# A change to a kernel

A Trainium2 kernel in Tile for eight cores. Each change is traced through the code before it is run; then its result is given, and at the end why.

## The reference

~~~python
import numpy as np
import jax
import jax.numpy as jnp
def _softmax(x, axis=-1):
    return jax.nn.softmax(x, axis=axis)
def _gelu(x):
    return jax.nn.gelu(x, approximate=True)
def _silu(x):
    return jax.nn.silu(x)
def _sigmoid(x):
    return jax.nn.sigmoid(x)
def _layernorm(x, axis=-1, eps=1e-5):
    m = jnp.mean(x, axis=axis, keepdims=True)
    v = jnp.var(x, axis=axis, keepdims=True)
    return (x - m) / jnp.sqrt(v + eps)
def _scatter_add(tgt, idx, src, axis=0):
    return tgt.at[idx].add(src)
def _segment_sum(src, seg, n):
    return jax.ops.segment_sum(src, seg, n)
kernel_name = 'mk_conv_preact_d1_conv_nhwc256_26b083'
def setup_float32(seed: int = 0):
    np.random.seed(seed)
    _w = jnp.asarray
    def _rec_inputs():
        import jax
        import jax.numpy as jnp
        _gk = jax.random.key(0)
        x = -0.0003957 + 1 * jax.random.normal(jax.random.fold_in(_gk, 1), (16, 56, 56, 256), jnp.float32)
        return x
    x = _rec_inputs()
    def _L0_conv_setup():
        import jax, jax.numpy as jnp
        import numpy as np
        def _threshold(w):
            return 0.7 * jnp.mean(jnp.abs(w))
        def _compute_alpha(w):
            t = _threshold(w)
            kept = jnp.where(w > t, w, 0.0) + jnp.where(w < -t, w, 0.0)
            kept_abs = jnp.abs(kept)
            n = jnp.sum((kept_abs > 0).astype(w.dtype))
            return jnp.sum(kept_abs) / n
        def _ternary(w):
            t = _threshold(w)
            return jnp.sign(jnp.sign(w + t) + jnp.sign(w - t))
        key = jax.random.key(0)
        k1, k2 = jax.random.split(key)
        x = jax.random.normal(k1, (16, 56, 56, 256), dtype=jnp.float32)
        W = jax.random.normal(k2, (3, 3, 256, 256), dtype=jnp.float32) * 0.02
        b = jnp.zeros((256,), dtype=jnp.float32)
        return {'x': x, 'W': W, 'b': b}
    _L0_conv_all = _L0_conv_setup()
    _L0_conv_in = {k: v for k, v in _L0_conv_all.items() if k in ('W', 'b', )}
    del _L0_conv_all
    return {
        "x": x,
        "L0_conv_W": _L0_conv_in["W"],
        "L0_conv_b": _L0_conv_in["b"],
    }
def reference_float32(x, L0_conv_W, L0_conv_b):
    import jax
    import jax.numpy as jnp
    def _L0_conv_ref(x, W, b):
        import jax, jax.numpy as jnp
        import numpy as np
        def _threshold(w):
            return 0.7 * jnp.mean(jnp.abs(w))
        def _compute_alpha(w):
            t = _threshold(w)
            kept = jnp.where(w > t, w, 0.0) + jnp.where(w < -t, w, 0.0)
            kept_abs = jnp.abs(kept)
            n = jnp.sum((kept_abs > 0).astype(w.dtype))
            return jnp.sum(kept_abs) / n
        def _ternary(w):
            t = _threshold(w)
            return jnp.sign(jnp.sign(w + t) + jnp.sign(w - t))
        alpha = _compute_alpha(W)
        w_q = alpha * _ternary(W)
        y = jax.lax.conv_general_dilated(x, w_q, window_strides=(1, 1), padding='SAME', dimension_numbers=('NHWC', 'HWIO', 'NHWC'))
        return jax.nn.relu(y + b)
    def _gn(v, G=32, eps=1e-5):
        B_, H_, W_, C_ = v.shape
        g = v.reshape(B_, H_, W_, G, C_ // G)
        m = jnp.mean(g, axis=(1, 2, 4), keepdims=True)
        s = jnp.var(g, axis=(1, 2, 4), keepdims=True)
        return ((g - m) / jnp.sqrt(s + eps)).reshape(v.shape)
    def _ln_c(v, eps=1e-6):
        m = jnp.mean(v, axis=-1, keepdims=True)
        s = jnp.var(v, axis=-1, keepdims=True)
        return (v - m) / jnp.sqrt(s + eps)
    def _ln_t(v, eps=1e-5):
        m = jnp.mean(v, axis=-1, keepdims=True)
        s = jnp.var(v, axis=-1, keepdims=True)
        return (v - m) / jnp.sqrt(s + eps)
    def _to_tokens(v):
        B_, H_, W_, C_ = v.shape
        return v.reshape(B_, H_ * W_, C_)
    def _from_tokens(t, like):
        return t.reshape(like.shape)
    x = x + _L0_conv_ref(_gn(x), L0_conv_W, L0_conv_b)
    return x
_drawn_inputs = setup_float32
def setup_float32(seed=0):
    import zlib
    import numpy as np
    out = dict(_drawn_inputs(seed))
    spreads = {'L0_conv_b': (0.0, 0.1)}
    factors = {}
    for name, (base, spread) in spreads.items():
        noise = np.random.default_rng([zlib.crc32(name.encode()), seed]).standard_normal(out[name].shape)
        drawn = base * np.exp(spread * noise) if base else spread * noise
        out[name] = jnp.asarray(drawn.astype(out[name].dtype))
    for name, factor in factors.items():
        out[name] = (out[name] * factor).astype(out[name].dtype)
    return out
def setup_inputs():
    return {k: jnp.asarray(v).astype(jnp.bfloat16) for k, v in setup_float32(0).items()}
def reference(**inputs):
    out = reference_float32(**{k: v.astype(jnp.float32) for k, v in inputs.items()})
    return jax.tree.map(lambda v: v.astype(jnp.bfloat16), out)
~~~

## The kernel

This version passes the check below.

~~~python
from concourse import bass, mybir
from concourse.libnrt import PhysicalAddress, get_dma_mask_from_physical, logical_to_physical_core_id
BF = mybir.dt.bfloat16
F32 = mybir.dt.float32
ALU = mybir.AluOpType
ACTF = mybir.ActivationFunctionType
AX = mybir.AxisListType
D = 6
LA = 2
NR = 24
HD = (NR - 1) % D
IMG = 1568
CR = 2
WARM = 5
SPLIT = (21, 22)
def input_shard_spec():
    return {"x": (("core_a", "core_b", "hbm"), None, None, None)}
def _phys(base, k, arm):
    return logical_to_physical_core_id(base + k, arm.node_id_4, trn_type="TRN2")
def kernel(tc, ins, outs):
    nc = tc.nc
    x, w, b, out = ins["x"], ins["L0_conv_W"], ins["L0_conv_b"], outs[0]
    pid = nc.sync.partition_id()
    pin = tc.keep_in_program_order
    xf = x.rearrange("b h (w t) c -> (b h w) (t c)", t=2)
    of = out.rearrange("b h (w t) c -> (b h w) (t c)", t=2).rearrange("(s i q) f -> s i q f", s=8, i=2)
    wf = w.rearrange("a b (k p) c -> k p (a b) c", p=128)
    with (
        tc.sbuf_pool(name="big", bufs=1) as big,
        tc.sbuf_pool(name="tmp", bufs=2) as tmp,
        tc.psum_pool(name="pa", bufs=2) as pa,
        tc.psum_pool(name="pb", bufs=2) as pb,
        tc.psum_pool(name="pt", bufs=3) as pt,
        tc.psum_pool(name="pm", bufs=1) as pm,
    ):
        xn = big.tile([128, 2, 12, 516], BF, name="xn")
        xl = big.tile([128, 516], BF, name="xl")
        h = big.tile([128, 2, 4, IMG], BF, name="h")
        V = big.tile([128, 2, 2, 4, 58 * 28], BF, name="V")
        VL = big.tile([128, 8, 3, 64], BF, name="VL")
        wr = big.tile([128, 2, 9, 256], BF, name="wr")
        T = big.tile([128, 2, 3, 3, 256], BF, name="T")
        U12 = big.tile([128, 2, 3, 2, 256], BF, name="U12")
        bb = big.tile([128, 256], BF, name="bb")
        B = big.tile([128, 256], F32, name="B")
        ident = big.tile([128, 128], BF, name="ident")
        identf = big.tile([128, 128], F32, name="identf")
        onesb = big.tile([128, 1], BF, name="onesb")
        onesf = big.tile([128, 128], F32, name="onesf")
        gm = big.tile([128, 128], F32, name="gm")
        recv = [big.tile([128, 7, 512], BF, name=f"recv{d}") for d in range(D)]
        recvl = big.tile([64, 7, 512], BF, name="recvl")
        xh = big.tile([128, 2, 128], BF, name="xh")
        first = big.tile([128, 64], BF, name="first")
        def load(i, t0, n):
            q0 = i * IMG + t0 * 128
            nc.sync.dma_start(out=xn[:, i, t0:t0 + n, 2:514], in_=xf[q0:q0 + n * 128, :].rearrange("(t p) f -> p t f", p=128))
        def load_left(i):
            nc.sync.dma_start(out=xl[32 * i:32 * i + 32, 2:514], in_=xf[i * IMG + 1536:(i + 1) * IMG, :])
        warm = big.tile([128, 512], BF, name="warm")
        nc.vector.memset(warm[:], 0.0)
        nc.vector.memset(xl[:], 0.0)
        load(0, 0, 2)
        for k in range(2):
            nc.sync.dma_start(out=wr[:, k], in_=wf[k])
        load(0, 2, 2)
        load(0, 4, 2)
        load_left(0)
        load(0, 6, 2)
        load(0, 8, 2)
        load(0, 10, 1)
        load(0, 11, 1)
        nc.sync.dma_start(out=bb[:], in_=b[None, :].to_broadcast([128, 256]))
        for par in range(2):
            nc.sync.dma_start_transpose(out=h[:, 1, par::2, :], in_=xf[IMG:2 * IMG, par * 256:par * 256 + 256])
        load(1, 0, 6)
        load(1, 6, 5)
        halves = xn[:, 1, 11, 2:514].rearrange("p (h t c) -> p h t c", h=2, t=2)
        H0 = 11 * 128
        for u in range(2):
            rows = xf[IMG + H0 + 64 * u:IMG + H0 + 64 * u + 64, :].rearrange("p (t s c) -> s p t c", t=2, s=2)
            for s in range(2):
                nc.sync.dma_start(out=halves[64 * s:64 * s + 64, u], in_=rows[s])
        for i in range(2):
            rows = xf[i * IMG + 1536:(i + 1) * IMG, :].rearrange("p (t s c) -> s p t c", t=2, s=2)
            for s in range(2):
                nc.sync.dma_start(out=xh[64 * s + 32 * i:64 * s + 32 * i + 32], in_=rows[s])
        epst = big.tile([128, 1], F32, name="epst")
        nc.vector.memset(epst[:], 1e-5)
        nc.vector.memset(onesf[:], 1.0)
        nc.vector.memset(onesb[:], 1.0)
        tiny = big.tile([128, 1], F32, name="tiny")
        nc.scalar.activation(tiny[:], epst[:], ACTF.Sqrt)
        wu = pa.tile([128, 2, 256], F32, name="A")
        def keep_warm(n):
            for _ in range(n):
                pin(nc.tensor.matmul(wu[:].rearrange("p a c -> p (a c)"), lhsT=warm[:, 0:128], rhs=warm[:], start=True, stop=True))
        keep_warm(WARM)
        wps = pb.tile([128, 4], F32, name="Bp")
        misc = pm.tile([128, 512], F32, name="misc")
        gram, aps = misc[:, 0:258], misc[:, 260:265]
        cnt = pa.tile([128, 2, 256], F32, name="A")
        nps = cnt[:, 0, 0:1]
        def fill(n):
            for _ in range(n):
                pin(nc.tensor.matmul(cnt[:, 1], lhsT=warm[:, 0:128], rhs=warm[:, 0:256], start=False, stop=True, skip_group_check=True))
        mps = [misc[:, 272 + 4 * i:276 + 4 * i] for i in range(2)]
        nc.gpsimd.memset(ident[:], 1.0)
        nc.gpsimd.affine_select(out=ident[:], in_=ident[:], compare_op=ALU.is_equal, fill=0.0, base=0, pattern=[[-1, 128]], channel_multiplier=1)
        nc.gpsimd.memset(identf[:], 1.0)
        nc.gpsimd.affine_select(out=identf[:], in_=identf[:], compare_op=ALU.is_equal, fill=0.0, base=0, pattern=[[-1, 128]], channel_multiplier=1)
        nc.gpsimd.memset(gm[:], -1.0 / (8 * 3136))
        nc.gpsimd.affine_select(out=gm[:], in_=gm[:], compare_op=ALU.is_ge, fill=0.0, base=0, pattern=[[-8, 16], [0, 8]], channel_multiplier=1)
        nc.gpsimd.affine_select(out=gm[:], in_=gm[:], compare_op=ALU.is_ge, fill=0.0, base=7, pattern=[[8, 16], [0, 8]], channel_multiplier=-1)
        nc.gpsimd.memset(xl[:, 0:2], 1.0)
        nc.gpsimd.memset(xl[:, 514:516], 1.0)
        nc.gpsimd.memset(xn[:, 0, :, 0:2], 1.0)
        nc.gpsimd.memset(xn[:, 0, :, 514:516], 1.0)
        Vp = V[:].rearrange("p i k j f -> p (i k j) f")
        nc.gpsimd.memset(Vp[:, 0:8, 0:28], 0.0)
        nc.gpsimd.memset(Vp[:, 0:8, 57 * 28:58 * 28], 0.0)
        ws = big.tile([128, 4], F32, name="ws")
        aw = V[:, 1].rearrange("p k j f -> p (k j f)")[:, 0:4608].rearrange("p (k f) -> p k f", k=2)
        a4 = aw.rearrange("p k (d e c) -> p (k d) e c", e=3, c=256)
        junk = big.tile([128, 1568], BF, name="junk")
        wk = [wr[:, k].rearrange("p a c -> p (a c)") for k in range(2)]
        cut = (1792, 1344)
        nth = big.tile([128, 1], F32, name="nth")
        acc = big.tile([128, 5], F32, name="acc")
        def sgn(k, eng, r):
            pin(eng.tensor_scalar(T[:, k].rearrange("p d e c -> p (d e) c")[:, r], wr[:, k, r], 0.0, 0.5, op0=ALU.is_ge, op1=ALU.subtract))
        tp1 = pt.tile([128, 4, 256], BF, name="tp")
        def weights():
            i16 = mybir.dt.int16
            for k in range(2):
                c = cut[k]
                pin(nc.scalar.activation(aw[:, k, 0:c], wk[k][:, 0:c], ACTF.Abs, accum_out=ws[:, k:k + 1]))
                if k == 0:
                    sgn(0, nc.vector, slice(0, 9))
                pin(nc.vector.tensor_reduce(ws[:, 2 + k:3 + k], wk[k][:, c:2304], axis=AX.X, op=ALU.add, apply_absolute_value=True))
                pin(nc.vector.tensor_scalar(aw[:, k, c:2304].bitcast(i16), wk[k][:, c:2304].bitcast(i16), 0x7FFF, None, op0=ALU.bitwise_and))
            keep_warm(11)
            grams(2)
            pin(nc.tensor.matmul(wps[:], lhsT=onesf[:], rhs=ws[:], start=True, stop=True))
            sgn(1, nc.vector, slice(0, 6))
            grams(3)
            transposes(0, 2, 1, True, tp1)
            pin(nc.vector.tensor_reduce(tot[:], wps[:], axis=AX.X, op=ALU.add))
            pin(nc.vector.tensor_scalar(th[:], tot[:], 0.7 / 589824.0, None, op0=ALU.mult))
            pin(nc.vector.tensor_scalar(nth[:], tot[:], -0.7 / 589824.0, None, op0=ALU.mult))
        th = big.tile([128, 1], F32, name="th")
        tot = big.tile([128, 1], F32, name="tot")
        T4 = T[:].rearrange("p k d e c -> p (k d) e c")
        U4 = U12[:].rearrange("p k d e c -> p (k d) e c")
        a5 = aw.rearrange("p k (d e c) -> p (k d) e c", e=3, c=256)
        scratch = V[:, 1].rearrange("p k j f -> p (k j f)")
        g02 = scratch[:, 4608:7680].rearrange("p (a e c) -> p a e c", e=2, c=256)
        g1 = scratch[:, 7680:9216].rearrange("p (a c) -> p a c", c=256)
        s02 = scratch[:, 9216:10752].rearrange("p (a c) -> p a c", c=256)
        even = slice(0, 3, 2)
        def mask02():
            pin(nc.vector.tensor_scalar(g1, a5[:, :, 1], th[:, 0:1], None, op0=ALU.is_ge))
            pin(nc.vector.tensor_scalar(g02, a5[:, :, even], th[:, 0:1], None, op0=ALU.is_ge))
        def ternary(e, c=slice(0, 6)):
            pin(nc.vector.tensor_tensor(T4[:, c, e], g02[:, c, e // 2], T4[:, c, e], ALU.mult))
        def ternary1(c):
            pin(nc.gpsimd.tensor_tensor(T4[:, c, 1], g1[:, c], T4[:, c, 1], ALU.mult))
        def ssum(c, eng):
            pin(eng.tensor_tensor(s02[:, c], T4[:, c, 0], T4[:, c, 2], ALU.add))
        def count(e):
            mk = (g02[:, :, e // 2] if e != 1 else g1).rearrange("p a (b c) -> p a b c", c=128)
            for n in range(12):
                pin(nc.tensor.matmul(nps, lhsT=mk[:, n // 2, n % 2], rhs=onesb[:], start=(e == 0 and n == 0), stop=(e == 1 and n == 11), skip_group_check=True))
        def kept_sum(n, c0, c1):
            a = aw.rearrange("p k f -> p (k f)")
            dst = U12[:].rearrange("p k d e c -> p (k d e c)") if n == 0 else junk
            pin(nc.scalar.activation(dst[:, 0:c1 - c0], a[:, c0:c1], ACTF.Relu, bias=nth[:, 0:1], accum_out=acc[:, 1 + n:2 + n]))
        def usum(j, c):
            pin(nc.vector.tensor_tensor(U4[:, c, j], s02[:, c], T4[:, c, 1], (ALU.add, ALU.subtract)[j]))
        def rhs_of(j, k, dy):
            if j == 0:
                return T[:, k, dy, 0]
            if j == 3:
                return T[:, k, dy, 2]
            return U12[:, k, dy, j - 1]
        sums = big.tile([128, 2, 2], F32, name="sums")
        sqs = big.tile([128, 2, 4], F32, name="sqs")
        SC = [big.tile([128, 4], F32, name=f"SC{i}") for i in range(2)]
        def nat(i, t):
            if t < 12:
                return xn[:, i, t, 2:514], slice(0, 128), ident[:], 128
            return xl[:, 2:514], slice(0, 128), ident[:, 0:32], 32
        def grams(t):
            src, K, _, _ = nat(0, t)
            for par in range(2):
                for k in range(2):
                    s = src[:, par * 256 + k * 128:par * 256 + k * 128 + 128]
                    first, last = (t == 0 and par == 0), (t == 11 and par == 1)
                    one, g = 257 * k, 1 + 128 * k
                    if par == k:
                        wide = xn[:, 0, t] if t < 12 else xl
                        pin(nc.tensor.matmul(gram[:, 129 * k:129 * k + 129], lhsT=s, rhs=wide[:, 1 + 385 * k:130 + 385 * k], start=first and k == 0, stop=last, skip_group_check=True))
                        continue
                    pin(nc.tensor.matmul(gram[:, g:g + 128], lhsT=s, rhs=s, start=False, stop=last, skip_group_check=True))
                    pin(nc.tensor.matmul(gram[:, one:one + 1], lhsT=s, rhs=onesb[K, :], start=False, stop=last, skip_group_check=True))
        def transposes(i, t0, n, pinned=False, tp=None, at=0):
            if tp is None:
                tp = pt.tile([128, 4, 256], BF, name="tp")
            for tt in range(n):
                src, K, idm, wd = nat(i, t0 + tt)
                for par in range(2):
                    for k in range(2):
                        s = src[:, par * 256 + k * 128:par * 256 + k * 128 + 128]
                        tr = nc.tensor.transpose(tp[:, 2 * k + par, at + tt * 128:at + tt * 128 + wd], s, idm)
                        if pinned:
                            pin(tr)
            return tp, slice(t0 * 128, t0 * 128 + n * wd), n * wd
        def evac_raw(i, got):
            tp, f, wd = got
            pin(nc.scalar.copy(h[:, i, :, f], tp[:, :, 0:wd]))
        def evac_norm(i, got):
            tp, f, wd = got
            for k in range(2):
                pin(nc.scalar.activation(h[:, i, 2 * k:2 * k + 2, f], tp[:, 2 * k:2 * k + 2, 0:wd], ACTF.Identity, scale=SC[i][:, k:k + 1], bias=SC[i][:, 2 + k:3 + k]))
        own_pairs = big.tile([128, 2, 784], F32, name="pairs")
        def pairs(k, g):
            if k:
                return own_pairs[:, g]
            return wr[:, g].rearrange("p a c -> p (a c)").bitcast(F32)[:, 0:784]
        def pool_sum(k, g):
            f = slice(784 * g, 784 * g + 784)
            pin(nc.gpsimd.tensor_tensor(pairs(k, g), h[:, 1, 2 * k, f], h[:, 1, 2 * k + 1, f], ALU.add))
        def pair_moment(k, g):
            pin(nc.scalar.activation(junk[:, 0:784], pairs(k, g), ACTF.Copy, accum_out=sums[:, k, g:g + 1]))
        def square_moment(n):
            k, g = divmod(n, 4)
            src = h[:, 1, 2 * k + g // 2, 784 * (g % 2):784 * (g % 2) + 784]
            pin(nc.scalar.activation(junk[:, 0:784], src, ACTF.Square, accum_out=sqs[:, k, g:g + 1]))
        def stats(i, part=None):
            P = pin
            sc = SC[i]
            if part in (None, 0):
                st = st_t[i]
                if i == 0:
                    P(nc.vector.tensor_copy(st[:, 0:2], gram[:, 0:258:257]))
                    for k in range(2):
                        jk = tmp.tile([128, 128], F32, name="jk")
                        P(nc.vector.scalar_tensor_tensor(out=jk[:], in0=gram[:, 1 + k * 128:129 + k * 128], scalar=1.0, in1=identf[:], op0=ALU.mult, op1=ALU.mult, accum_out=st[:, 2 + k:3 + k]))
                else:
                    P(nc.vector.tensor_reduce(st[:, 0:2], sums[:], axis=AX.X, op=ALU.add))
                    P(nc.vector.tensor_reduce(st[:, 2:4], sqs[:], axis=AX.X, op=ALU.add))
            if part == (5 if i == 0 else 4):
                st = st_t[i]
                P(nc.tensor.matmul(mps[i], lhsT=gm[:], rhs=st[:], start=False, stop=True, skip_group_check=True))
            if part in (None, 1):
                mv = mv_t[i]
                for k in range(2):
                    m = mps[i]
                    P(nc.vector.tensor_scalar(sc[:, k:k + 1], m[:, k:k + 1], m[:, k:k + 1], m[:, 2 + k:3 + k], op0=ALU.mult, op1=ALU.add))
                P(nc.vector.tensor_copy(mv[:], mps[i]))
                P(nc.scalar.activation(sc[:, 0:2], sc[:, 0:2], ACTF.Sqrt, scale=-1.0, bias=epst[:]))
            if part in (None, 2):
                mv = mv_t[i]
                P(nc.vector.reciprocal(sc[:, 0:2], sc[:, 0:2]))
                if i == 1:
                    P(nc.vector.tensor_scalar(sc[:, 0:2], sc[:, 0:2], al[:, 0:1], None, op0=ALU.mult))
                if i == 0:
                    alpha(0)
                    scale_head((0,))
                P(nc.vector.tensor_tensor(sc[:, 2:4], mv[:, 0:2], sc[:, 0:2], ALU.mult))
        st_t = [big.tile([128, 4], F32, name=f"st{i}") for i in range(2)]
        mv_t = [big.tile([128, 4], F32, name=f"mv{i}") for i in range(2)]
        head = big.tile([128, 2, 168], F32, name="head")
        bias2x = big.tile([128, 2], F32, name="bias2x")
        def raw_head():
            P = lambda ins: pin(ins)
            r, ro = slice(0, 6), slice(1, 7)
            e, o = h5[:, 0, 0, :, r], h5[:, 0, 1, :, r]
            ef, off = h4[:, 0, 0, :, 0:168], h4[:, 0, 1, :, 0:168]
            P(nc.gpsimd.tensor_tensor(V5[:, 0, 0, :, ro][:, :, :, 1:28], o[:, :, :, 0:27], o[:, :, :, 1:28], ALU.subtract))
            P(nc.gpsimd.tensor_tensor(V5[:, 0, 3, :, ro][:, :, :, 0:27], e[:, :, :, 0:27], e[:, :, :, 1:28], ALU.subtract))
            P(nc.gpsimd.tensor_tensor(V[:, 0, :, 2, 28:196], off, ef, ALU.subtract))
            P(nc.gpsimd.tensor_tensor(head[:], ef, off, ALU.add))
        def edge_head(j):
            for k in range(2):
                e, o = h5[:, 0, 0, k, 0:6], h5[:, 0, 1, k, 0:6]
                if j == 0:
                    pin(nc.vector.tensor_scalar(V5[:, 0, 0, k, 1:7, 0:1], o[:, :, 0:1], mv_t[0][:, k:k + 1], -1.0, op0=ALU.add, op1=ALU.mult))
                else:
                    pin(nc.scalar.activation(V5[:, 0, 3, k, 1:7, 27:28], e[:, :, 27:28], ACTF.Identity, bias=mv_t[0][:, k:k + 1]))
        def scale_head(js):
            for k in range(2):
                sc = SC[0][:, k:k + 1]
                if js == (1,):
                    pin(nc.gpsimd.tensor_scalar(V[:, 0, k, 1, 28:196], head[:, k], sc, bias2x[:, k:k + 1], op0=ALU.mult, op1=ALU.add))
                else:
                    v = V[:, 0, k, js[0]:js[-1] + 1, 28:196]
                    pin(nc.vector.tensor_scalar(v, v, sc, None, op0=ALU.mult))
        def norm(i, f0, f1, P=lambda ins: ins, ks=(0, 1)):
            for k in ks:
                hk = h[:, i, 2 * k:2 * k + 2, f0:f1]
                pin(nc.scalar.activation(hk, hk, ACTF.Identity, scale=SC[i][:, k:k + 1], bias=SC[i][:, 2 + k:3 + k]))
        h5 = h[:].rearrange("p i (k e) (r c) -> p i e k r c", e=2, c=28)
        h4 = h[:].rearrange("p i (k e) f -> p i e k f", e=2)
        V5 = V[:].rearrange("p i k j (r c) -> p i j k r c", c=28)
        def borders(i, r0, r1):
            r, ro = slice(r0, r1), slice(r0 + 1, r1 + 1)
            e, o = h5[:, i, 0, :, r], h5[:, i, 1, :, r]
            pin(nc.gpsimd.tensor_scalar(V5[:, i, 0, :, ro][:, :, :, 0:1], o[:, :, :, 0:1], -1.0, None, op0=ALU.mult))
            pin(nc.gpsimd.tensor_copy(V5[:, i, 3, :, ro][:, :, :, 27:28], e[:, :, :, 27:28]))
        def wino_pool(i, r0, r1, P=lambda ins: ins):
            f, fo = slice(r0 * 28, r1 * 28), slice(r0 * 28 + 28, r1 * 28 + 28)
            ef, off = h4[:, i, 0, :, f], h4[:, i, 1, :, f]
            P(nc.gpsimd.tensor_tensor(V[:, i, :, 1, fo], ef, off, ALU.add))
            P(nc.gpsimd.tensor_tensor(V[:, i, :, 2, fo], off, ef, ALU.subtract))
        late = []
        def drain():
            for op in late:
                op()
            late.clear()
        def wino(i, r0, r1, js=(0, 3, 1, 2), P=lambda ins: ins, edges=True):
            r, ro = slice(r0, r1), slice(r0 + 1, r1 + 1)
            f, fo = slice(r0 * 28, r1 * 28), slice(r0 * 28 + 28, r1 * 28 + 28)
            e, o = h5[:, i, 0, :, r], h5[:, i, 1, :, r]
            ef, off = h4[:, i, 0, :, f], h4[:, i, 1, :, f]
            v = [V5[:, i, j, :, ro] for j in range(4)]
            for j in js:
                if j == 0:
                    P(nc.vector.tensor_tensor(v[0][:, :, :, 1:28], o[:, :, :, 0:27], o[:, :, :, 1:28], ALU.subtract))
                    if edges:
                        late.append(lambda: P(nc.vector.tensor_scalar(v[0][:, :, :, 0:1], o[:, :, :, 0:1], -1.0, None, op0=ALU.mult)))
                elif j == 3:
                    P(nc.vector.tensor_tensor(v[3][:, :, :, 0:27], e[:, :, :, 0:27], e[:, :, :, 1:28], ALU.subtract))
                    if edges:
                        late.append(lambda: P(nc.vector.tensor_copy(v[3][:, :, :, 27:28], e[:, :, :, 27:28])))
                elif j == 1:
                    P(nc.vector.tensor_tensor(V[:, i, :, 1, fo], ef, off, ALU.add))
                else:
                    P(nc.vector.tensor_tensor(V[:, i, :, 2, fo], off, ef, ALU.subtract))
        def left(i):
            Vi = V[:, i].rearrange("p k j f -> p (k j) f")
            for dy in range(3):
                dst, src = VL[:, :, dy, 32 * i:32 * i + 32], Vi[:, :, 1536 + dy * 28:1568 + dy * 28]
                if i == 0:
                    pin(nc.scalar.activation(dst, src, ACTF.Identity, scale=al[:, 0:1]))
                else:
                    pin(nc.scalar.copy(dst, src))
        al = big.tile([128, 2], F32, name="al")
        nk = big.tile([128, 2], F32, name="nk")
        rc = big.tile([128, 2], F32, name="rc")
        def alpha(step):
            if step == 0:
                pin(nc.vector.tensor_copy(acc[:, 0:1], nps))
                pin(nc.vector.tensor_scalar(acc[:, 4:5], nps, th[:, 0:1], None, op0=ALU.mult))
            elif step == 1:
                pin(nc.tensor.matmul(aps, lhsT=onesf[:], rhs=acc[:], start=False, stop=True, skip_group_check=True))
            elif step == 2:
                pin(nc.vector.tensor_copy(nk[:, 0:1], aps[:, 0:1]))
                pin(nc.vector.tensor_reduce(nk[:, 1:2], aps[:, 1:5], axis=AX.X, op=ALU.add))
            else:
                pin(nc.vector.reciprocal(rc[:], nk[:]))
                pin(nc.vector.tensor_scalar(B[:], bb[:], nk[:, 0:1], rc[:, 1:2], op0=ALU.mult, op1=ALU.mult))
                pin(nc.gpsimd.tensor_scalar(al[:, 0:1], nk[:, 1:2], rc[:, 0:1], 2.0, op0=ALU.mult, op1=ALU.mult))
        ps = {}
        p3 = {}
        def mm(i, t, js, P=lambda ins: ins):
            M = 128 if t < 12 else 64
            if (i, t) not in ps:
                ps[i, t] = (pa.tile([128, 2, 256], F32, name="A"), pt.tile([128, 2, 256], F32, name="tp") if (i, t) == (0, 1) else pb.tile([128, 2, 256], F32, name="Bp"))
            A, Bp = ps[i, t]
            if (i, t) not in p3:
                p3[i, t] = pt.tile([128, 2, 256], F32, name="tp") if (i, t) > (0, 1) else Bp
            last = p3[i, t]
            for j in js:
                dst = (Bp[:M, 0], A[:M, 0], A[:M, 1], last[:M, 1])[j]
                for n in range(6):
                    k, dy = divmod(n, 3)
                    lhsT = V[:, i, k, j, t * 128 + dy * 28:t * 128 + dy * 28 + 128]
                    P(nc.tensor.matmul(dst, lhsT=lhsT, rhs=rhs_of(j, k, dy), start=(n == 0), stop=(n == 5)))
        def evac(i, t, P=lambda ins: ins):
            M = 128 if t < 12 else 64
            A, Bp = ps[i, t]
            m1 = tmp.tile([128, 256], F32, name="m1")
            p = tmp.tile([128, 256], F32, name="p")
            q = tmp.tile([128, 256], F32, name="q")
            y = tmp.tile([128, 512], F32, name="y")
            r = tmp.tile([128, 512], BF, name="r")
            P(nc.vector.tensor_tensor(m1[:M], A[:M, 0], B[:M], ALU.add))
            drain()
            P(nc.vector.tensor_tensor(p[:M], m1[:M], A[:M, 1], ALU.add))
            P(nc.vector.tensor_tensor(q[:M], m1[:M], A[:M, 1], ALU.subtract))
            for e, u, op in ((0, p, ALU.add), (1, q, ALU.subtract)):
                c = slice(256 * e, 256 * e + 256)
                P(nc.vector.scalar_tensor_tensor(out=y[:, c], in0=u[:], scalar=0.5, in1=(Bp, p3[i, t])[e][:, e], op0=ALU.mult, op1=op))
                P(nc.scalar.activation(r[:, c], y[:, c], ACTF.Relu, scale=al[:, 0:1]))
            xr = xn[:, i, t, 2:514] if t < 12 else xl[:, 2:514]
            return lambda: P(nc.vector.tensor_tensor(xr, r[:M], xr, ALU.add))
        def mm_half(u):
            A = pa.tile([128, 2, 256], F32, name="A")
            Bp = pb.tile([128, 2, 256], F32, name="Bp")
            C = pt.tile([128, 2, 256], F32, name="tp")
            banks = (Bp[:, 0], A[:, 0], A[:, 1], C[:, 1])
            for j in (1, 2, 0, 3):
                if j == 1:
                    for s in range(2):
                        pin(nc.tensor.matmul(banks[1][64 * s:64 * s + 64, 0:128], lhsT=first[:], rhs=bb[:, 128 * s:128 * s + 128], start=True, stop=False))
                for n in range(6):
                    dy, k = divmod(n, 2)
                    f = H0 + 64 * u + dy * 28
                    lhsT = V[:, 1, k, j, f:f + 64] if u < 2 else VL[:, 4 * k + j, dy]
                    for s in range(2):
                        o = banks[j][64 * s:64 * s + 64, 0:128]
                        pin(nc.tensor.matmul(o, lhsT=lhsT, rhs=rhs_of(j, k, dy)[:, 128 * s:128 * s + 128], start=(n == 0 and j != 1), stop=(n == 5)))
            return banks
        def evac_scaled(banks, bias, w):
            m1 = tmp.tile([128, 256], F32, name="m1")
            p = tmp.tile([128, 256], F32, name="p")
            q = tmp.tile([128, 256], F32, name="q")
            y = tmp.tile([128, 2, 256], F32, name="y")
            if bias is None:
                pin(nc.scalar.copy(m1[:, 0:w], banks[1][:, 0:w]))
            else:
                pin(nc.vector.tensor_tensor(m1[:, 0:w], banks[1][:, 0:w], bias[:], ALU.add))
            drain()
            pin(nc.vector.tensor_tensor(p[:, 0:w], m1[:, 0:w], banks[2][:, 0:w], ALU.add))
            pin(nc.vector.tensor_tensor(q[:, 0:w], m1[:, 0:w], banks[2][:, 0:w], ALU.subtract))
            for e, u, op in ((0, p, ALU.add), (1, q, ALU.subtract)):
                pin(nc.vector.scalar_tensor_tensor(out=y[:, e, 0:w], in0=u[:, 0:w], scalar=0.5, in1=banks[3 * e][:, 0:w], op0=ALU.mult, op1=op))
                yield e, y[:, e, 0:w]
        def evac_full(t):
            A, Bp = ps[1, t]
            r = tmp.tile([128, 2, 256], BF, name="r")
            xr = xn[:, 1, t, 2:514].rearrange("p (e c) -> p e c", e=2)
            (e0, y0), (e1, y1) = evac_scaled((Bp[:, 0], A[:, 0], A[:, 1], p3[1, t][:, 1]), bb, 256)
            pin(nc.scalar.activation(r[:, 0], y0, ACTF.Relu))
            pin(nc.vector.scalar_tensor_tensor(out=xr[:, 1], in0=y1, scalar=0.0, in1=xr[:, 1], op0=ALU.max, op1=ALU.add))
            pin(nc.vector.tensor_tensor(xr[:, 0], r[:, 0], xr[:, 0], ALU.add))
        def evac_split(cc, t):
            A, Bp = ps[1, t]
            xr = xn[:, 1, t, 2:514].rearrange("p (e c) -> p e c", e=2)
            for e, y in evac_scaled((Bp[:, 0], A[:, 0], A[:, 1], p3[1, t][:, 1]), bb, 256):
                pin(nc.vector.scalar_tensor_tensor(out=xr[:, e], in0=y, scalar=0.0, in1=xr[:, e], op0=ALU.max, op1=ALU.add))
                send_part(cc, 12 + t, e)
        def evac_half(u, banks):
            r = tmp.tile([128, 2, 256], BF, name="r")
            xr, xo = half_x(u), half_out(u).rearrange("p (t s c) -> p s t c", t=2, s=2)
            for e, y in evac_scaled(banks, None, 128):
                if u < 2:
                    pin(nc.scalar.activation(r[:, e, 0:128], y, ACTF.Relu))
                else:
                    for s in range(2):
                        z = slice(64 * s, 64 * s + 64)
                        pin(nc.vector.scalar_tensor_tensor(out=xo[:, s, e], in0=y[z], scalar=0.0, in1=xr[z, e], op0=ALU.max, op1=ALU.add))
            if u < 2:
                for s in range(2):
                    z = slice(64 * s, 64 * s + 64)
                    pin(nc.vector.tensor_tensor(xo[:, s], r[z, :, 0:128], xr[z], ALU.add))
        def half_out(u):
            if u < 2:
                return wr[64 * u:64 * u + 64, 0, 0:2].rearrange("p a c -> p (a c)")
            return wr[0:64, 0, 2:4].rearrange("p a c -> p (a c)")
        def half_x(u):
            return halves[:, u] if u < 2 else xh[:]
        def half_recv(u):
            return recv[HD][64 * u:64 * u + 64] if u < 2 else recvl[:]
        def send_half(cc, u):
            credits = cc.sems[D + 2:]
            sem = (cc.sems[HD], cc.sems[D + 1], cc.sems[D])[u]
            xo, into = half_out(u), half_recv(u)
            for arm in tc.SwitchCoreId([mybir.EngineType.Pool]):
                rank = arm.logical % 8
                base = arm.logical - rank
                me = arm.pa.phys
                ph0 = _phys(base, 0, arm)
                if rank == 0:
                    total = sum(bin(get_dma_mask_from_physical(_phys(base, k, arm), me)).count("1") for k in range(1, 8))
                    cc.wait_inc(sem, total, acquire=[into])
                else:
                    p0 = PhysicalAddress.from_phys(ph0, node_id=arm.node_id_4)
                    m = get_dma_mask_from_physical(me, ph0)
                    if u == 0:
                        cc.wait_inc(credits[HD], CR, block_collective=True)
                    cc.remote_dma(into[:, rank - 1], xo, remote_sem=sem, pid=p0.pnc, routing_id=p0.rid, dma_engine_mask=m)
            pieces = [(1, H0 + 64 * u, 64, 0)] if u < 2 else [(j, 1536, 32, 32 * j) for j in range(2)]
            for j, q0, n, o in pieces:
                nc.sync.dma_start(out=of[0, j, q0:q0 + n, :], in_=xo[o:o + n], cond=(pid == 0))
            for j, q0, n, o in pieces:
                nc.sync.dma_start(out=of[1:8, j, q0:q0 + n, :].rearrange("s p f -> p s f"), in_=into[o:o + n], cond=(pid == 0))
        def send_part(cc, rr, e):
            credits = cc.sems[D + 2:]
            d = rr % D
            t = rr - 12
            sem = cc.sems[d] if e == 0 else cc.sems[2 * D + 2 + SPLIT.index(rr)]
            c = slice(256 * e, 256 * e + 256)
            mine, into = xn[:, 1, t, 2 + 256 * e:258 + 256 * e], recv[d][:, :, c]
            for arm in tc.SwitchCoreId([mybir.EngineType.Pool]):
                rank = arm.logical % 8
                base = arm.logical - rank
                me = arm.pa.phys
                ph0 = _phys(base, 0, arm)
                if rank == 0:
                    total = sum(bin(get_dma_mask_from_physical(_phys(base, k, arm), me)).count("1") for k in range(1, 8))
                    g = (rr + LA) % D
                    if e == 0 and rr + LA < NR:
                        cc.remote_sem_update_broadcast(credits[g], release=[recv[g][:]])
                        cc.wait_inc(credits[g], CR, acquire=[recv[g][:]])
                    cc.wait_inc(sem, total, acquire=[into])
                else:
                    p0 = PhysicalAddress.from_phys(ph0, node_id=arm.node_id_4)
                    m = get_dma_mask_from_physical(me, ph0)
                    if e == 0:
                        cc.wait_inc(credits[d], CR, block_collective=True)
                    cc.remote_dma(recv[d][:, rank - 1, c], mine, remote_sem=sem, pid=p0.pnc, routing_id=p0.rid, dma_engine_mask=m)
            q = slice(t * 128, t * 128 + 128)
            nc.sync.dma_start(out=of[0, 1, q, c], in_=mine, cond=(pid == 0))
            nc.sync.dma_start(out=of[1:8, 1, q, c].rearrange("s p f -> p s f"), in_=into, cond=(pid == 0))
        def send(cc, rr):
            recv_sems, credits = cc.sems[:D], cc.sems[D + 2:]
            d = rr % D
            i, t = divmod(rr, 12)
            for arm in tc.SwitchCoreId([mybir.EngineType.Pool]):
                rank = arm.logical % 8
                base = arm.logical - rank
                me = arm.pa.phys
                ph0 = _phys(base, 0, arm)
                if rank == 0:
                    total = sum(bin(get_dma_mask_from_physical(_phys(base, k, arm), me)).count("1") for k in range(1, 8))
                    if rr == 0:
                        cc.wait_entry_barrier(synchronizes=[recv[0][:]])
                    g = (rr + LA) % D
                    if D <= rr + LA < NR:
                        cc.remote_sem_update_broadcast(credits[g], release=[recv[g][:]])
                        cc.wait_inc(credits[g], CR, acquire=[recv[g][:]])
                    cc.wait_inc(recv_sems[d], total, acquire=[recv[d][:]])
                else:
                    p0 = PhysicalAddress.from_phys(ph0, node_id=arm.node_id_4)
                    m = get_dma_mask_from_physical(me, ph0)
                    if rr >= D:
                        cc.wait_inc(credits[d], CR, block_collective=True)
                    cc.remote_dma(recv[d][:, rank - 1], xn[:, i, t, 2:514], remote_sem=recv_sems[d], pid=p0.pnc, routing_id=p0.rid, dma_engine_mask=m)
            q = slice(t * 128, t * 128 + 128)
            nc.sync.dma_start(out=of[0, i, q, :], in_=xn[:, i, t, 2:514], cond=(pid == 0))
            nc.sync.dma_start(out=of[1:8, i, q, :].rearrange("s p f -> p s f"), in_=recv[d][:], cond=(pid == 0))
        g0 = transposes(0, 0, 2, True)
        for t in range(2):
            grams(t)
        tp0 = g0[0]
        pin(nc.scalar.copy(h[:, 0, :, 0:168], tp0[:, :, 0:168]))
        raw_head()
        weights()
        for t in (4, 5, 12, 6, 7, 8, 9, 10, 11):
            grams(t)
        kept_sum(0, 0, 3072)
        kept_sum(1, 3072, 3968)
        mask02()
        sgn(1, nc.vector, slice(6, 9))
        ternary1(slice(0, 3))
        ternary1(slice(3, 6))
        ternary(0)
        ternary(2, slice(0, 1))
        transposes(0, 3, 1, True, tp1, 128)
        q1 = (tp1, slice(256, 512), 256)
        stats(0, 0)
        count(0)
        count(2)
        stats(0, 5)
        ternary(2, slice(1, 5))
        ssum(slice(0, 3), nc.gpsimd)
        count(1)
        stats(0, 1)
        ssum(slice(3, 4), nc.gpsimd)
        edge_head(0)
        edge_head(3)
        q2 = transposes(0, 4, 2, True, pb.tile([128, 4, 256], BF, name="Bp"))
        q3 = transposes(0, 6, 2, True)
        stats(0, 2)
        pin(nc.vector.tensor_scalar(bias2x[:], SC[0][:, 2:4], 2.0, None, op0=ALU.mult))
        scale_head((2, 3))
        ternary(2, slice(5, 6))
        ssum(slice(4, 6), nc.vector)
        usum(0, slice(0, 3))
        scale_head((1,))
        for k in range(2):
            pin(nc.scalar.activation(h[:, 0, 2 * k:2 * k + 2, 168:256], tp0[:, 2 * k:2 * k + 2, 168:256], ACTF.Identity, scale=SC[0][:, k:k + 1], bias=SC[0][:, 2 + k:3 + k]))
        evac_norm(0, q1)
        kept_sum(2, 3968, 4608)
        borders(0, 6, 11)
        pin(nc.gpsimd.memset(recvl[:, 0, 0:2], 0.0))
        usum(0, slice(3, 6))
        usum(1, slice(0, 3))
        usum(1, slice(3, 6))
        q4 = pa.tile([128, 4, 256], BF, name="A")
        transposes(0, 8, 1, True, q4)
        mm(0, 0, (0, 3), pin)
        transposes(0, 9, 1, True, q4, 128)
        q4 = (q4, slice(1024, 1280), 256)
        mm(0, 0, (1,), pin)
        evac_norm(0, q4)
        evac_norm(0, q2)
        wino(0, 6, 11, (0, 3), pin, False)
        rows1 = [(7 * c, 7 * c + 7) for c in range(8)]
        with tc.collective(replica_groups=[list(range(8))], shared_outs=[*[r[:] for r in recv], recvl[:]], sems=2 * D + 2 + len(SPLIT)) as cc:
            mm(0, 0, (2,), pin)
            alpha(1)
            alpha(2)
            wino_pool(0, 6, 11, pin)
            alpha(3)
            wino_pool(0, 11, 15, pin)
            wino_pool(0, 15, 20, pin)
            mm(0, 1, (0, 3, 1, 2), pin)
            nc.gpsimd.memset(Vp[:, 8:16, 0:28], 0.0)
            nc.gpsimd.memset(Vp[:, 8:16, 57 * 28:58 * 28], 0.0)
            def bias2():
                nc.gpsimd.tensor_scalar(bb[:], bb[:], 2.0, None, op0=ALU.mult)
                nc.gpsimd.memset(first[:], 0.0)
                nc.gpsimd.memset(first[0:1], 1.0)
            def fold(c, js=(0, 3)):
                return (1, *rows1[c], js)
            dve = {0: (0, 11, 15, (0, 3)), 1: (0, 15, 20, (0, 3)), 2: (0, 20, 25, (0, 3)), 3: (0, 25, 29, (0, 3)),
                   4: (0, 29, 38, (0, 3)), 5: (0, 38, 47, (0, 3)), 6: (0, 47, 56, (0, 3)),
                   9: fold(0), 10: fold(1), 11: fold(2), 12: fold(3), 13: fold(4), 15: fold(5), 17: fold(6), 19: fold(7)}
            pool = {0: (0, 20, 25), 1: (0, 25, 29), 2: (0, 29, 38), 4: (0, 38, 47), 6: (0, 47, 56)}
            pool.update({r: (1, *rows1[c]) for c, r in enumerate((8, 9, 10, 11, 12, 13, 14, 16))})
            norms = {8: (0,), 9: (1, 2), 10: (3,), 11: (4,), 12: (5,), 13: (6,), 14: (7,)}
            sets = {0: 5, 3: 6}
            squares = {2: (0, 1, 2), 3: (3, 4), 4: (5, 6), 5: (7,)}
            halfsums = {4: ((1, 0),), 5: ((1, 1),), 6: ((0, 0), (0, 1))}
            pairings = {2: (1,), 4: (0,)}
            def after(rr):
                for c in norms.get(rr, ()):
                    norm(1, 28 * rows1[c][0], 28 * rows1[c][1])
                if rr == 3:
                    bias2()
                if rr in pool:
                    wino_pool(*pool[rr])
                for k in pairings.get(rr, ()):
                    pool_sum(k, 0)
                    pool_sum(k, 1)
            for t in range(12):
                if t > 1:
                    mm(0, t, (1, 2, 0, 3), pin)
                    if t == 8:
                        stats(1, 4)
                if t in sets:
                    got = transposes(0, 2 * sets[t], 2 if sets[t] < 6 else 1, True)
                add = evac(0, t, pin)
                if t == 0:
                    evac_norm(0, q3)
                if t == 8:
                    stats(1, 1)
                if t == 0:
                    got5 = got
                elif t in sets:
                    evac_norm(0, got)
                if t == 1:
                    evac_norm(0, got5)
                for n in squares.get(t, ()):
                    square_moment(n)
                for kg in halfsums.get(t, ()):
                    pair_moment(*kg)
                if t in dve:
                    wino(*dve[t], P=pin)
                if t == 7:
                    stats(1, 0)
                add()
                if t == 8:
                    stats(1, 2)
                send(cc, t)
                after(t)
            for t in range(11):
                mm(1, t, (1, 2, 0, 3), pin)
                if 12 + t in SPLIT:
                    evac_split(cc, t)
                else:
                    evac_full(t)
                if 12 + t in dve:
                    wino(*dve[12 + t], P=pin)
                if 12 + t not in SPLIT:
                    send(cc, 12 + t)
                after(12 + t)
                if t == 1:
                    left(0)
                if t == 9:
                    left(1)
            for u in range(3):
                evac_half(u, mm_half(u))
                send_half(cc, u)
~~~

## The check

Each version is built for the chip and then run in the instruction-level simulator with its race detector on. The run must end, and the outputs must be finite and agree with the reference within bounds. A version can fail by a data race, a semaphore race, a deadlock, NaN or inf, wrong values, a read of memory that it has not written, or a refusal by the build. The simulator fills memory that was never written with NaN and refuses most reads of bytes that still belong to an earlier tile. Tile gives a tile its slot at its first write; tiles of one tag take their slots in the order in which the code first writes them, while other ready work may be reordered; a deadlock over slots is found when the kernel is built.

## Change 1, to the kernel above

~~~diff
--- before.py
+++ after.py
@@ -12,7 +12,7 @@
 IMG = 1568
 CR = 2
 WARM = 5
-SPLIT = (21, 22)
+SPLIT = (18, 19, 20, 21, 22)
 def input_shard_spec():
     return {"x": (("core_a", "core_b", "hbm"), None, None, None)}
 def _phys(base, k, arm):
@@ -262,12 +262,14 @@
             if part in (None, 2):
                 mv = mv_t[i]
                 P(nc.vector.reciprocal(sc[:, 0:2], sc[:, 0:2]))
-                if i == 1:
-                    P(nc.vector.tensor_scalar(sc[:, 0:2], sc[:, 0:2], al[:, 0:1], None, op0=ALU.mult))
+                shift = lambda: P(nc.vector.tensor_tensor(sc[:, 2:4], mv[:, 0:2], sc[:, 0:2], ALU.mult))
                 if i == 0:
                     alpha(0)
                     scale_head((0,))
-                P(nc.vector.tensor_tensor(sc[:, 2:4], mv[:, 0:2], sc[:, 0:2], ALU.mult))
+                    shift()
+                else:
+                    late.append(lambda: P(nc.vector.tensor_scalar(sc[:, 0:2], sc[:, 0:2], al[:, 0:1], None, op0=ALU.mult)))
+                    later.append(shift)
         st_t = [big.tile([128, 4], F32, name=f"st{i}") for i in range(2)]
         mv_t = [big.tile([128, 4], F32, name=f"mv{i}") for i in range(2)]
         head = big.tile([128, 2, 168], F32, name="head")
@@ -314,10 +316,11 @@
             P(nc.gpsimd.tensor_tensor(V[:, i, :, 1, fo], ef, off, ALU.add))
             P(nc.gpsimd.tensor_tensor(V[:, i, :, 2, fo], off, ef, ALU.subtract))
         late = []
-        def drain():
-            for op in late:
+        later = []
+        def drain(ops=late):
+            for op in ops:
                 op()
-            late.clear()
+            ops.clear()
         def wino(i, r0, r1, js=(0, 3, 1, 2), P=lambda ins: ins, edges=True):
             r, ro = slice(r0, r1), slice(r0 + 1, r1 + 1)
             f, fo = slice(r0 * 28, r1 * 28), slice(r0 * 28 + 28, r1 * 28 + 28)
@@ -388,6 +391,10 @@
             P(nc.vector.tensor_tensor(m1[:M], A[:M, 0], B[:M], ALU.add))
             drain()
             P(nc.vector.tensor_tensor(p[:M], m1[:M], A[:M, 1], ALU.add))
+            if later:
+                drain(later)
+                norm(1, 28 * rows1[0][0], 28 * rows1[0][1])
+                wino_pool(1, *rows1[0])
             P(nc.vector.tensor_tensor(q[:M], m1[:M], A[:M, 1], ALU.subtract))
             for e, u, op in ((0, p, ALU.add), (1, q, ALU.subtract)):
                 c = slice(256 * e, 256 * e + 256)
@@ -444,7 +451,8 @@
         def evac_half(u, banks):
             r = tmp.tile([128, 2, 256], BF, name="r")
             xr, xo = half_x(u), half_out(u).rearrange("p (t s c) -> p s t c", t=2, s=2)
-            for e, y in evac_scaled(banks, None, 128):
+            parts = evac_scaled(banks, None, 128)
+            for e, y in parts if u < 2 else list(parts):
                 if u < 2:
                     pin(nc.scalar.activation(r[:, e, 0:128], y, ACTF.Relu))
                 else:
@@ -620,8 +628,8 @@
                    4: (0, 29, 38, (0, 3)), 5: (0, 38, 47, (0, 3)), 6: (0, 47, 56, (0, 3)),
                    9: fold(0), 10: fold(1), 11: fold(2), 12: fold(3), 13: fold(4), 15: fold(5), 17: fold(6), 19: fold(7)}
             pool = {0: (0, 20, 25), 1: (0, 25, 29), 2: (0, 29, 38), 4: (0, 38, 47), 6: (0, 47, 56)}
-            pool.update({r: (1, *rows1[c]) for c, r in enumerate((8, 9, 10, 11, 12, 13, 14, 16))})
-            norms = {8: (0,), 9: (1, 2), 10: (3,), 11: (4,), 12: (5,), 13: (6,), 14: (7,)}
+            pool.update({r: (1, *rows1[c]) for c, r in enumerate((9, 10, 11, 12, 13, 14, 16), 1)})
+            norms = {9: (1,), 10: (2,), 11: (3,), 12: (4, 5), 13: (6,), 14: (7,)}
             sets = {0: 5, 3: 6}
             squares = {2: (0, 1, 2), 3: (3, 4), 4: (5, 6), 5: (7,)}
             halfsums = {4: ((1, 0),), 5: ((1, 1),), 6: ((0, 0), (0, 1))}
~~~

### Trace

1. Hunks in order.
 - `SPLIT` grows from (21, 22) to (18, 19, 20, 21, 22). This touches `evac_split`, `send_part`, the collective's `sems` count and `SPLIT.index(rr)`.
 - `stats(1, 2)` now queues the `al` multiply on `late` and the shift on a new list `later`. Both write `SC[1]`.
 - `drain` takes a list argument whose default is `late`.
 - `evac` drains `later` after `p`, then emits `norm` and `wino_pool` for `rows1[0]`.
 - `evac_half` materialises the generator for u = 2. This touches `y`, `p` and `q` in pool `tmp`.
 - The `pool` and `norms` schedules for image 1 are renumbered.

2. Semaphore indices. `sems=2 * D + 2 + len(SPLIT)` gives 12 + 2 + 5 = 19, so indices 0 to 18.
 - `send_part` uses `cc.sems[2 * D + 2 + SPLIT.index(rr)]`: 14 for rr 18, 16 for rr 20 and 18 for rr 22, all in range.
 - Credits are `cc.sems[D + 2:]`, indexed 0 to 5, hence sems 8 to 13. The halves use 5, 7 and 6. Nothing overlaps.
 - The count rises from 16 to 19. The Trainium skill's overview gives 256 hardware semaphores per core. How many the collective helper will hand out is not printed, so that stays a small open risk.

3. Can a split round meet increments of another round on one semaphore?
 - At rr = 18, d = 0 and the e = 0 half uses sem 0, as rr = 12 did. A peer sends only after `cc.wait_inc(credits[d], CR, block_collective=True)`. Rank 0 broadcasts credits[0] for rr 18 at rr 16, after its rr 12 wait on sem 0.
 - At rr = 19, credits[1] come from `send` at rr 17, after the rr 13 wait.
 - At rr = 20, credits[2] come from `send_part` at rr 18 with e = 0: `if e == 0 and rr + LA < NR`, 20 < 24.
 - At rr = 21 and 22 the grants come from rr 19 and 20, now in `send_part`, with the same broadcast and wait.
 - At rr = 23, credits[5] come from rr 21, as `send_half` with u = 0 expects.
 - At rr = 22, 24 < 24 is false, so there is no stray grant. Each credit is granted once and consumed once per round.
 - The e = 1 semaphores 14 to 18 serve one round each, so no other increment can meet their waits.

4. Does a half arrive in a buffer that is still being stored? The grant carries `release=[recv[g][:]]`. For rr 20 the buffer is recv[2], whose earlier stores were issued in round 14, before the grant at 18. The e = 1 transfer follows the e = 0 credit wait in the same collective sequence. Rounds 18 to 22 are the last uses of recv[0] to recv[4], so nothing later releases a buffer with two outstanding halves. `into = recv[d][:, :, c]` has columns 0:256 or 256:512, and `mine` is xn columns 2:258 or 258:514. The stores cover both column halves of `of`.

5. Cross-core order. Rank 0 at rr 18 broadcasts credits[2], waits for it, waits on sem 0, then on sem 14. A peer at rr 18 needs credits[0], which rank 0 issued at 16. No rank 0 wait precedes the grant its senders need. At 19, grant 3 precedes the wait on sem 1 in the same way. No cycle forms.

6. `evac_split` at t = 6, 7 and 8 in place of `evac_full`. It reads `Bp[:, 0]`, both halves of A and `p3[1, t][:, 1]`, all created by `mm(1, t, ...)` just before. `drain()` in `evac_scaled` runs the edges queued by `fold(6)` at rr 17 when rr 18 comes. `fold(7)` at rr 19 queues edges that rr 20 drains. `mm(1, 10)` reads to position 1463, padded row 52, inside chunk 7 (rows 50 to 56), so those edges are ready. `left(1)`, after t = 9, reads the same chunk, also after the drain. Each vector op has at most one PSUM tensor input.

7. Names and default binding. `late = []` and `later = []` precede `def drain(ops=late)`, so the default is the same object that `wino` and `stats` append to, and `ops.clear()` empties it in place. `stats` looks up `later`, and `evac` looks up `later` and `rows1`, as closures of the kernel. `rows1` is assigned before the collective block, and the first `evac` call is inside that block. Every name is bound.

8. Order of the scale chain for image 1.
 - t = 8: `mm`, `stats(1, 4)`, `evac(0, 8)` with `later` still empty, `stats(1, 1)`, `add()`, then `stats(1, 2)`: the reciprocal is emitted, one op goes on `late` and one on `later`. 8 is in neither `norms` nor `pool` now.
 - t = 9: `evac` emits m1, then `drain()` emits the `al` multiply, then p, then `drain(later)` emits `sc[:, 2:4] = mv * sc`. The shift therefore sees reciprocal times `al`, as before.
 - Between the reciprocal and that multiply, does anything read `SC[1]`? `norm(1, ...)` is the only reader, and its first call follows `drain(later)`.
 - For i = 0 the order is still `alpha(0)`, `scale_head((0,))`, `shift()`.

9. Is every chunk normalised once, before its readers?
 - norms: chunk 0 in evac(0, 9), 1 after 9, 2 after 10, 3 after 11, 4 and 5 after 12, 6 after 13, 7 after 14. Each chunk appears once.
 - pool: `enumerate((9, 10, 11, 12, 13, 14, 16), 1)` yields 9→1, 10→2, 11→3, 12→4, 13→5, 14→6, 16→7, with chunk 0 in `evac`. In `after`, norms precede pool in the same call, so 12→4 holds, and 13→5 follows the norm at 12.
 - dve: `fold(0)` at 9 comes after `evac`. `fold(1)` at 10 follows the norm after 9, `fold(2)` at 11 that after 10, `fold(3)` at 12 that after 11, `fold(4)` at 13 that after 12, and `fold(5)` at 15 that after 12. All are covered.
 - Raw h readers, `square_moment` (t up to 5) and `pool_sum` (rounds 2 and 4), precede the in-place norm.
 - mm(1, 2) reads to padded row 15, chunk 2, written by pool at 10 and by vector at 11. mm(1, 5) reads row 29, chunk 4, from 12 and 13.

10. Pinned order cycle in evac(0, 9)? Vector runs m1, multiply, p, shift, q, y. Scalar runs norm (needs shift), then the Relu (needs y). The GpSimd `wino_pool` needs norm and is emitted before `send(9)`, whose transfer needs `add`. None of these waits on something behind it. It touches h and V in SBUF only, never PSUM.

11. `list(parts)` for u = 2. Both results live in one `y` tile, columns e = 0 and e = 1, with no slot rotated between them. p and q stay live with two buffers. The consumer's `y[z]` and `xr[z, e]` both start at partition 0 or both at 64, so no quadrant mismatch arises for the Vector engine. For u < 2 the generator runs as before.

12. Weighing. The riskiest new access is image 1's normalisation reading `SC[1]` after two deferred writes. It closes by the sequence `drain()`, p, `if later: drain(later)`, `norm(...)` in evac(0, 9). The second risk is the reuse of recv and its semaphores under five split rounds, closed by the grant at rr + LA under e = 0. What remains is the unseen allotment of 19 collective semaphores. The forecast is a pass.

Verdict before the run: it passes the check (chance of passing: 88 in 100).

### Result

The version passed the check.

## Why change 1 passed

A near version gave wrong values:

~~~text
AssertionError: relative error 2.565138e+00 > 2e-2
assert 2.565138050308915 < 0.02
~~~

From that version to this one:

~~~diff
--- before.py
+++ after.py
@@ -395,4 +395,5 @@
                 drain(later)
                 norm(1, 28 * rows1[0][0], 28 * rows1[0][1])
+                wino_pool(1, *rows1[0])
             P(nc.vector.tensor_tensor(q[:M], m1[:M], A[:M, 1], ALU.subtract))
             for e, u, op in ((0, p, ALU.add), (1, q, ALU.subtract)):
@@ -628,5 +629,5 @@
                    9: fold(0), 10: fold(1), 11: fold(2), 12: fold(3), 13: fold(4), 15: fold(5), 17: fold(6), 19: fold(7)}
             pool = {0: (0, 20, 25), 1: (0, 25, 29), 2: (0, 29, 38), 4: (0, 38, 47), 6: (0, 47, 56)}
-            pool.update({r: (1, *rows1[c]) for c, r in enumerate((8, 9, 10, 11, 12, 13, 14, 16))})
+            pool.update({r: (1, *rows1[c]) for c, r in enumerate((9, 10, 11, 12, 13, 14, 16), 1)})
             norms = {9: (1,), 10: (2,), 11: (3,), 12: (4, 5), 13: (6,), 14: (7,)}
             sets = {0: 5, 3: 6}
~~~

The scale and shift of image 1 are now finished inside `evac(0, 9)`: `drain()` runs the `al` multiply, then `drain(later)` writes `sc[:, 2:4]`. Chunk 0 of `h` is normalised in place only after that, by `norm(1, 28 * rows1[0][0], 28 * rows1[0][1])`. Every reader that builds `V` from chunk 0 has to be emitted behind this line.

The easiest place to break was `wino_pool` on chunk 0, which writes `V` planes 1 and 2. The near version kept `enumerate((8, 9, ...))`, so `after(8)` ran it one round before the norm. Tile kept that program order: the in-place norm had to follow the read, and planes 1 and 2 were built from raw `h`. Planes 0 and 3 came from `fold(0)` at 9, after the norm. Finite but mixed operands fit the message "relative error 2.565138e+00 > 2e-2". It names no buffer, but these lines are the only difference.

The passing version starts the enumeration at 9 with index 1 and puts `wino_pool(1, *rows1[0])` directly behind the norm. The deciding rule is Tile's: it orders accesses as written and does not know which value was intended. In the original kernel `norms` had `8: (0,)`, and `after` runs norms before pool.

On a chip. No chip run of this version is shown, and a pass in the simulator leaves that open.

The trace in hindsight. The forecast was right. Steps 8 and 9 decided it, by placing chunk 0's norm after the shift and its pool transform in `evac` behind the norm.

Step 5 is false in "waits for it, waits on sem 0": on rank 0 those `cc.wait_inc` calls only declare counts and hold no engine; later uses of the `acquire=` buffers wait. Of the `cc.wait_inc` calls, only the peers' `block_collective=True` credit wait holds Pool by itself, and no rank 0 wait precedes the grant its senders need, so the conclusion of no cycle stands.

Step 6 is incomplete in "reads the same chunk": `left(1)` does read rows of chunk 7, but it reads positions 1536 to 1623, padded rows 54 to 57, and row 57 is the memset border.

The run settles the doubt in step 2 about 19 collective semaphores: the build accepted them.

To carry over. When an in-place normalisation is moved later in a schedule, list every reader of that chunk on every engine and check that each one that needs the normalised values is emitted behind it. Tile will faithfully order a reader left in front, and the result is wrong values instead of a race.
